# A change to a kernel

A Trainium2 kernel in raw Bass. Each change is traced through the code before it is run; then its result is given, and at the end why.

## The inputs

From the reference program:

~~~python
kernel_name = 'mk_adaln_d1_jaxref_r8_610ca8'
~~~

The reference program's inputs, by name, type and shape:

~~~text
L0_attn_hidden_states: float32 [1, 1024, 512]
L0_attn_scales_q: float32 [4, 4096]
L0_attn_scales_k: float32 [4, 1024]
L0_attn_scales_v: float32 [4, 1024]
L0_attn_scales_o: float32 [32, 512]
L0_attn_qw_q: int32 [512, 4096]
L0_attn_qw_k: int32 [512, 1024]
L0_attn_qw_v: int32 [512, 1024]
L0_attn_qw_o: int32 [4096, 512]
L0_ffn_W_gate: float16 [1792, 512]
L0_ffn_W_up: float16 [1792, 512]
L0_ffn_W_down: float16 [512, 1792]
L0_c: float32 [1, 512]
L0_wmod: float32 [512, 3072]
~~~

## The kernel

This version passes the check below. Parts that the changes do not touch are left out, as marked.

~~~python
from contextlib import ExitStack
from concourse import mybir
ALU = mybir.AluOpType
ACT = mybir.ActivationFunctionType
AX = mybir.AxisListType
F32 = mybir.dt.float32
F32R = mybir.dt.float32r
BF16 = mybir.dt.bfloat16
F16 = mybir.dt.float16
I32 = mybir.dt.int32
P = 128
S, H = 1024, 512
NH, NKV, HD = 32, 8, 128
HPG = NH // NKV
M = 1792
KT = H // P
ST = S // P
QB = 512
NB = S // QB
TPB = QB // P
# ... lines 21 to 23 left out
JWK, JWV, JWQ, JWO = 0, 1, 2, 2 + HPG
SCALE = float(HD) ** -0.5
EPS = 1e-5
# ... lines 27 to 29 left out
def f32(ap):
    return ap.bitcast(F32)
class Allocator:
    def __init__(self, nc, ctx):
        self.nc, self.ctx = nc, ctx
    def sbuf(self, name, shape, dt=F32):
        return self.ctx.enter_context(self.nc.sbuf_tensor(name, shape, dt))
# ... lines 37 to 40 left out
    def psum(self, name, shape, dt=F32):
        return self.ctx.enter_context(self.nc.psum_tensor(name, shape, dt))
    def sem(self, name):
        return self.ctx.enter_context(self.nc.semaphore(name))
class Normalise:
    def __init__(self, al, tag, x, xn, z, shift, scale1, ident, hT_hi, hT_lo):
        self.x, self.xn, self.z, self.shift, self.scale1 = x, xn, z, shift, scale1
        self.ident, self.hT_hi, self.hT_lo = ident, hT_hi, hT_lo
# ... lines 49 to 52 left out
    def use(self, banks, columns=None):
        self.banks = banks
        if columns is not None:
            self.stats, self.mv, self.var, self.std, self.rstd, self.fix = columns
    def tokens_dve(self, dve, b):
        x, mv, var, std, rstd, fix = self.x, self.mv, self.var, self.std, self.rstd, self.fix
        tiles, half = range(b * TPB, (b + 1) * TPB), slice(b * TPB, (b + 1) * TPB)
        for i in tiles:
            dve.bn_stats(self.stats[:, i, :], x[:, i, :]).then_inc(self.stats_done, 1)
        for i in tiles:
            dve.wait_ge(self.stats_done, i + 1)
            dve.bn_aggr(mv[:, i, :], self.stats[:, i, :]).then_inc(self.aggr_done, 1)
        dve.wait_ge(self.aggr_done, (b + 1) * TPB)
        dve.tensor_scalar(var[:, half], mv[:, half, 1], EPS, None, ALU.add).then_inc(self.var_done, 1)
        step = 5 * b
        dve.wait_ge(self.std_done, b + 1)
        dve.reciprocal(rstd[:, half], std[:, half]).then_inc(self.rstd_done, 1)
        dve.wait_ge(self.rstd_done, step + 1)
        dve.tensor_tensor(fix[:, half], rstd[:, half], rstd[:, half], ALU.mult).then_inc(self.rstd_done, 1)
        dve.wait_ge(self.rstd_done, step + 2)
        dve.tensor_tensor(fix[:, half], fix[:, half], var[:, half], ALU.mult).then_inc(self.rstd_done, 1)
        dve.wait_ge(self.rstd_done, step + 3)
        dve.tensor_scalar(fix[:, half], fix[:, half], -0.5, 1.5, ALU.mult, ALU.add).then_inc(self.rstd_done, 1)
        dve.wait_ge(self.rstd_done, step + 4)
        dve.tensor_tensor(rstd[:, half], rstd[:, half], fix[:, half], ALU.mult).then_inc(self.rstd_done, 1)
        dve.wait_ge(self.rstd_done, step + 5)
        for i in tiles:
            dve.tensor_scalar(self.xn[:, i, :], x[:, i, :], mv[:, i, 0:1], rstd[:, i:i + 1],
                              ALU.subtract, ALU.mult).then_inc(self.xn_done, 1)
    def root_act(self, act, b):
        half = slice(b * TPB, (b + 1) * TPB)
        act.wait_ge(self.var_done, b + 1)
        act.activation(self.std[:, half], self.var[:, half], ACT.Sqrt).then_inc(self.std_done, 1)
    def piece_pe(self, pe, n):
        b, kt = n // KT, n % KT
        if kt == 0:
            pe.wait_ge(self.xn_done, (b + 1) * TPB)
        banks = len(self.banks)
        if n >= banks:
            pe.wait_ge(self.modulated, n - banks + 1)
        for t in range(TPB):
            mm = pe.transpose(self.banks[n % banks][:, t * P:(t + 1) * P],
                              self.xn[:, b * TPB + t, kt * P:(kt + 1) * P], self.ident[:, :])
        mm.then_inc(self.turned, 1)
    def piece_act(self, act, n):
        b, kt = n // KT, n % KT
        act.wait_ge(self.turned, n + 1)
        if n >= 2:
            act.wait_ge(self.lo_done, n - 1)
        act.activation(self.z[:, n % 2, :], self.banks[n % len(self.banks)], ACT.Identity,
                       bias=self.shift[:, kt:kt + 1], scale=self.scale1[:, kt:kt + 1]).then_inc(self.modulated, 1)
        act.wait_ge(self.modulated, n + 1)
        act.copy(self.hT_hi[:, kt, b * QB:(b + 1) * QB], self.z[:, n % 2, :]).then_inc(self.hi_done, 1)
    def piece_lo(self, eng, n):
        b, kt = n // KT, n % KT
        c = slice(b * QB, (b + 1) * QB)
        eng.wait_ge(self.hi_done, n + 1)
        eng.tensor_tensor(self.hT_lo[:, kt, c], self.z[:, n % 2, :], f32(self.hT_hi[:, kt, c]),
                          ALU.subtract).then_inc(self.lo_done, 1)
def chunks_of(n):
    b, t = n // (HPG * TPB), n % TPB
    first = n if b == 0 else HPG * TPB + 2 * (n - HPG * TPB)
    width = b * TPB + t + 1
    return [(first + k, TPB * k, min(TPB, width - TPB * k)) for k in range(b + 1)]
# ... lines 117 to 125 left out
def attention_phase(nc, hT_hi, hT_lo, acc, ident, masks, kT_hi, kT_lo, pT_hi, pT_lo, x, z2, norm2, gates, mod_cols, raw,
# ... lines 127 to 130 left out
    with ctx:
        al = Allocator(nc, ctx)
        sbuf, psum, sem = al.sbuf, al.psum, al.sem
        cosT, sinT = sbuf("cosT", [P, S]), sbuf("sinT", [P, S])
        v_hi, v_lo = sbuf("v_hi", [P, ST, HD], F32R), sbuf("v_lo", [P, ST, HD], F32R)
        kv_parts = [al.sbuf_shared(n, [P, KT, HD], [P, H]) for n in ("wk_hi", "wk_lo", "wv_hi", "wv_lo")]
        q_parts = [[al.sbuf_shared(f"wq_{n}{h}", [P, KT, HD], [P, H]) for n in ("hi", "lo")] for h in range(HPG)]
        (wk_hi, wk_lo, wv_hi, wv_lo), kv_places = [x[0] for x in kv_parts], [x[1] for x in kv_parts]
        wq_hi, wq_lo = [x[0][0] for x in q_parts], [x[1][0] for x in q_parts]
# ... lines 140 to 144 left out
        qT_hi, qT_lo = sbuf("qT_hi", [P, 2, QB], F32R), sbuf("qT_lo", [P, 2, QB], F32R)
        swapped, roped = sbuf("swapped", [P, QB]), sbuf("roped", [P, QB])
        cosed, sined = gates[:, 0, :], gates[:, 1, :]
        probs = sbuf("probs", [P, 2, S])
        vT = probs[:, 0, :]
        roped_k = sbuf("roped_k", [P, NB, QB])
        (ctx_hi, w_shift), (ctx_lo, w_scale1) = (al.sbuf_shared(n, [P, HPG, QB]) for n in ("ctx_hi", "ctx_lo"))
        ctx_full = sbuf("ctx_full", [P, QB])
        r_spread = z2
        neg_max = sbuf("neg_max", [P, 2])
        mod_sign, mod_mag = sbuf("mod_sign", [P, 2 * KT]), sbuf("mod_mag", [P, 2 * KT])
        row_sum = sbuf("row_sum", [P, 2, TPB])
        row_recip = sbuf("row_recip", [P, 2, TPB])
        ps = psum("ps", [P, 8, 512])
# ... lines 159 to 182 stand in the diff
        gate_ready, gate_copied = sem("gate_ready"), sem("gate_copied")
        residual_scaled = [sem("residual_scaled_pool"), sem("residual_scaled_dve")]
        residual_added = [sem(f"residual_added{b}") for b in range(NB)]
        tables_loaded = sem("tables_loaded")
        w_loaded = [sem("w_loaded0"), sem("w_loaded1")]
        w_dequant, w_hi_done, w_lo_done = sem("w_dequant"), sem("w_hi_done"), sem("w_lo_done")
        k_proj, k_swapped, k_cos, k_sin, k_roped, k_hi_done, k_lo_done = (
            sem(n) for n in ("k_proj", "k_swapped", "k_cos", "k_sin", "k_roped", "k_hi_done", "k_lo_done"))
        v_proj, v_copied, v_turned, v_hi_done, v_lo_done = (
            sem(n) for n in ("v_proj", "v_copied", "v_turned", "v_hi_done", "v_lo_done"))
        q_proj, q_swapped, q_cos, q_sin, q_roped, q_hi_done, q_lo_done = (
            sem(n) for n in ("q_proj", "q_swapped", "q_cos", "q_sin", "q_roped", "q_hi_done", "q_lo_done"))
        scores_ready, min_ready, probs_ready = sem("scores_ready"), sem("min_ready"), sem("probs_ready")
        turn_ready, turn_hi, turn_lo = sem("turn_ready"), sem("turn_hi"), sem("turn_lo")
        recip_ready, r_turned, r_copied = sem("recip_ready"), sem("r_turned"), sem("r_copied")
        ctx_ready, ctx_scaled, ctx_hi_done, ctx_lo_done = (
            sem(n) for n in ("ctx_ready", "ctx_scaled", "ctx_hi_done", "ctx_lo_done"))
        out_ready, out_added = sem("out_ready"), sem("out_added")
# ... lines 201 to 209 left out
        def jobs_in(g, u, last):
            before = sum(len(x) for x in JOBS_IN[:u])
            jobs = []
            for i, k in enumerate(JOBS_IN[u]):
# ... lines 214 to 220 left out
        def out_tile(g, u, t, first):
            if u == 0:
                return None if first else (1, t, g * ST - TPB + t, CTX)
            if (u - OUT_AT, t) in OUT_SLOTS:
                i = OUT_SLOTS.index((u - OUT_AT, t))
                return 0, i, g * ST + i, PROJ
# ... lines 227 to 237 left out
        def w_parts(k):
            if k == JWK:
                hi, lo = wk_hi, wk_lo
            elif k == JWV:
                hi, lo = wv_hi, wv_lo
            elif k < JWO:
                hi, lo = wq_hi[k - JWQ], wq_lo[k - JWQ]
            else:
                return wo_hi[k - JWO][:, :], wo_lo[k - JWO][:, :]
            return hi[:, :, :].rearrange("p t n -> p (t n)"), lo[:, :, :].rearrange("p t n -> p (t n)")
# ... lines 248 to 253 left out
        def wait_bank(eng, g, kind, number):
            at = USES.index((kind, number))
            if at < 2 and g == 0:
                return
            before, k = USES[at - 2]
            gb = g if at >= 2 else g - 1
            if before == "T":
                eng.wait_ge(turn_lo, gb * CHUNKS + k + 1)
            else:
                eng.wait_ge(r_copied, gb * UNITS + k + 1)
        def chunk(bank, nj):
            return TURN[bank][:, 0:nj * P].rearrange("p (j q) -> p j q", q=P)
# ... lines 266 to 271 stand in the diff
            eng.wait_ge(scaled, count)
            eng.tensor_tensor(acc[:, i, :], acc[:, i, :], x[:, i, :], ALU.add).then_inc(done, 1)
        @block.sync
        def _(sp):
            def load_job(g, k, slot):
                sp.dma_start(w_int[:, slot, :], wjobs[g, k]).then_inc(w_loaded[slot], 16)
                sp.dma_start(w_scale[:, slot, :], sjobs[g, k].partition_broadcast(P)).then_inc(w_loaded[slot], 16)
            def load_x(b, loaded):
                sp.dma_start(x[:, b * TPB:(b + 1) * TPB, :],
                             x_dram[b * QB:(b + 1) * QB, :].rearrange("(t p) n -> p t n", p=P)).then_inc(loaded[b], 16)
            def load_mod2(j):
                col, places, _ = MOD2[j]
                for kt in range(KT):
                    sp.dma_start(places[kt][:, :], wmod_dram[kt * P:(kt + 1) * P, col * H:(col + 1) * H])\
# ... lines 286 to 294 stand in the diff
            load_x(1, x_loaded)
            for k in range(1, AHEAD):
                if k >= 2:
                    sp.wait_ge(w_dequant, k - 1)
                load_job(0, k, k % 2)
                if k == 1:
                    sp.dma_start(cosT[:, :], cos_dram).then_inc(tables_loaded, 16)
                    sp.dma_start(sinT[:, :], sin_dram).then_inc(tables_loaded, 16)
            for g, k, number, slot in all_jobs(0, False)[:2]:
                sp.wait_ge(w_dequant, number - 1)
                load_job(g, k, slot)
            def body(g, first, last):
# ... lines 307 to 309 left out
                for u in range(UNITS):
# ... lines 311 to 314 left out
                    if last and u in MOD2_LOAD:
                        j = MOD2_LOAD.index(u)
                        if j == 0:
                            sp.wait_ge(v_proj, NKV * NB)
                        elif j == 1:
                            sp.wait_ge(mod2_sums, KT)
                        else:
                            sp.wait_ge(q_proj, g * UNITS + HPG + 2 * (j - 1))
                        load_mod2(j)
                if last:
                    sp.wait_ge(ctx_ready, NKV * UNITS)
                    for b in range(NB):
# ... lines 327 to 332 left out
        def _(pool):
            pool.memset(ones[:, :], 1.0).then_inc(ones_ready, 1)
            def w_lo(number, k, slot):
                hi, lo = w_parts(k)
                pool.wait_ge(w_hi_done, number + 1)
                pool.tensor_tensor(lo, w_full[:, slot, :], f32(hi), ALU.subtract).then_inc(w_lo_done, 1)
            def q_add(unit):
                pool.wait_ge(q_sin, unit + 1)
                pool.tensor_tensor(roped[:, :], cosed, sined, ALU.add).then_inc(q_roped, 1)
            def ctx_lo_part(g, u):
# ... lines 343 to 354 stand in the diff
            pool.memset(f32(pT_lo[:, 7, 2 * P:3 * P]), 0.0).then_inc(ctx_lo_done, 1)
            for k in (4, 5):
                w_lo(k, k, k % 2)
            q_add(0)
            pool.memset(acc[:, :, :], 0.0).then_inc(out_added, 1)
            def body(g, first, last):
                for u in range(UNITS):
                    if not (last and u == UNITS - 1):
                        pool.wait_ge(q_lo_done, g * UNITS + u + 1)
                        q_add(g * UNITS + u + 1)
                    for w in range(UNITS):
                        if ctx_split_slot(w)[0] == u:
                            ctx_lo_part(g, w)
                    for _, k, number, slot in jobs_in(g, u, last):
                        w_lo(number, k, slot)
                ctx_lo_part(g, UNITS - 2)
                if last:
# ... lines 372 to 381 left out
                    pool.wait_ge(norm2.lo_done, 2)
                    for n in range(2, KT):
                        norm2.piece_lo(pool, n)
            over_groups(body)
        @block.scalar
        def _(act):
            def w_hi(number, k, slot):
                act.wait_ge(w_dequant, number + 1)
                act.copy(w_parts(k)[0], w_full[:, slot, :]).then_inc(w_hi_done, 1)
            def swap_halves(src):
                act.copy(swapped[0:64, :], src[64:128, :])
                return act.copy(swapped[64:128, :], src[0:64, :])
            def q_swap(unit, src):
                act.wait_ge(q_proj, unit + 1)
                swap_halves(src).then_inc(q_swapped, 1)
            def q_hi(unit, u):
                act.wait_ge(q_roped, unit + 1)
                act.copy(qT_hi[:, u % 2, :], roped[:, :]).then_inc(q_hi_done, 1)
            def turn(g, n):
                for c, j0, nj in chunks_of(n):
                    act.wait_ge(turn_ready, g * CHUNKS + c + 1)
                    act.copy(turned_parts(n, j0, nj)[0], chunk(bank_of("T", c), nj)).then_inc(turn_hi, 1)
            def r_copy(g, u):
# ... lines 405 to 407 left out
                act.copy(r_spread[:, u % 2, :], TURN[bank_of("R", u)]).then_inc(r_copied, 1)
            def ctx_hi_part(g, u):
# ... lines 410 to 412 left out
                act.copy(ctx_hi[:, u % HPG, :], ctx_full[:, :]).then_inc(ctx_hi_done, 1)
            def k_swap(g, half):
                act.wait_ge(k_proj, g * NB + half + 1)
                if half:
                    act.wait_ge(k_sin, g * NB + half)
                swap_halves(KEYS[half]).then_inc(k_swapped, 1)
            def k_hi(g, half):
                act.wait_ge(k_roped, g * NB + half + 1)
                act.copy(kT_hi[:, half * QB:(half + 1) * QB], roped_k[:, half, :]).then_inc(k_hi_done, 1)
            def v_copy(g, half):
                act.wait_ge(v_proj, g * NB + half + 1)
                act.copy(vT[:, half * QB:(half + 1) * QB], VALUES[half]).then_inc(v_copied, 1)
            def v_hi_part(g):
                act.wait_ge(v_turned, g + 1)
# ... lines 427 to 457 stand in the diff
                    width = (u // HPG * TPB + t + 1) * P
                    more = not (last and u == UNITS - 1)
                    if t == 0 and more:
                        q_swap(g * UNITS + u + 1, PROJ)
                    if n >= 2:
                        turn(g, n - 2)
                    if u and t == 2:
                        r_copy(g, u - 1)
                    act.wait_ge(min_ready, g * TILES + n + 1)
                    act.activation(probs[:, n % 2, 0:width], SCORES[n % 2][:, 0:width], ACT.Exp,
                                   bias=neg_max[:, n % 2:n % 2 + 1], scale=-1.0,
                                   accum_out=row_sum[:, u % 2, t:t + 1]).then_inc(probs_ready, 1)
                    if t == 1 and more:
                        q_hi(g * UNITS + u + 1, u + 1)
# ... lines 472 to 475 left out
                    if 2 <= t < 2 + len(jobs):
                        _, k, number, slot = jobs[t - 2]
                        w_hi(number, k, slot)
                ctx_hi_part(g, UNITS - 2)
                if not last:
                    k_swap(g + 1, 0)
                    k_swap(g + 1, 1)
                turn(g, TILES - 2)
                if not last:
                    k_hi(g + 1, 0)
                    v_copy(g + 1, 0)
                turn(g, TILES - 1)
                r_copy(g, UNITS - 1)
                if not last:
                    k_hi(g + 1, 1)
                    v_copy(g + 1, 1)
# ... lines 492 to 494 left out
                else:
                    for j in range(2):
                        act.wait_ge(gate_ready, j + 1)
                        act.copy(gates[:, j, :], GATE_ROWS[j]).then_inc(gate_copied, 1)
                    norm2.root_act(act, 0)
                    for n in range(KT):
                        norm2.piece_act(act, n)
# ... lines 502 to 504 left out
        def _(dve):
            def dequant(g, k, number, slot, count):
                dve.wait_ge(w_loaded[slot], count * 32)
                if not (isinstance(number, int) and number < 2):
                    dve.wait_ge(w_lo_done, number - 1)
                dve.scalar_tensor_tensor(out=w_full[:, slot, :], in0=w_int[:, slot, :], scalar=-ZERO,
                                         in1=w_scale[:, slot, :], op0=ALU.add, op1=ALU.mult).then_inc(w_dequant, 1)
            def q_rope(unit, u, src, first=False):
                c = slice(u // HPG * QB, (u // HPG + 1) * QB)
                dve.wait_ge(q_swapped, unit + 1)
                if not first:
                    dve.wait_ge(q_roped, unit)
                dve.scalar_tensor_tensor(out=cosed, in0=src, scalar=-SCALE, in1=cosT[:, c],
                                         op0=ALU.mult, op1=ALU.mult).then_inc(q_cos, 1)
                dve.scalar_tensor_tensor(out=sined, in0=swapped[:, :], scalar=-SCALE, in1=sinT[:, c],
                                         op0=ALU.mult, op1=ALU.mult).then_inc(q_sin, 1)
            def q_lo_part(unit, u):
                dve.wait_ge(q_hi_done, unit + 1)
                dve.tensor_tensor(qT_lo[:, u % 2, :], roped[:, :], f32(qT_hi[:, u % 2, :]),
                                  ALU.subtract).then_inc(q_lo_done, 1)
            def k_rope(g, half):
# ... lines 526 to 528 left out
                dve.tensor_tensor(roped_k[:, half, :], KEYS[half], cosT[:, c], ALU.mult).then_inc(k_cos, 1)
                if not isinstance(g, int) or g:
                    dve.wait_ge(q_roped, g * UNITS + 1)
                dve.tensor_tensor(sined, swapped[:, :], sinT[:, c], ALU.mult).then_inc(k_sin, 1)
                dve.wait_ge(k_cos, i)
                dve.wait_ge(k_sin, i)
                dve.tensor_tensor(roped_k[:, half, :], roped_k[:, half, :], sined, ALU.add).then_inc(k_roped, 1)
                dve.wait_ge(k_roped, i)
            def k_lo_part(g, half):
                c = slice(half * QB, (half + 1) * QB)
                dve.wait_ge(k_hi_done, g * NB + half + 1)
                dve.tensor_tensor(kT_lo[:, c], roped_k[:, half, :], f32(kT_hi[:, c]),
                                  ALU.subtract).then_inc(k_lo_done, 1)
            def v_lo_part(g):
                dve.wait_ge(v_hi_done, g + 1)
                dve.tensor_tensor(v_lo[:, :, :].rearrange("p t d -> p (t d)"), VTURN,
                                  f32(v_hi[:, :, :].rearrange("p t d -> p (t d)")), ALU.subtract).then_inc(v_lo_done, 1)
            def turn(g, n):
                for c, j0, nj in chunks_of(n):
                    hi, lo = turned_parts(n, j0, nj)
                    dve.wait_ge(turn_hi, g * CHUNKS + c + 1)
                    dve.tensor_tensor(lo, chunk(bank_of("T", c), nj), f32(hi), ALU.subtract).then_inc(turn_lo, 1)
            def recip(g, u):
# ... lines 552 to 554 left out
                dve.reciprocal(row_recip[:, u % 2, :], row_sum[:, u % 2, :]).then_inc(recip_ready, 1)
            def ctx_scale(g, u):
# ... lines 557 to 559 left out
                dve.tensor_tensor(ctx_full[:, :], CTX, r_spread[:, u % 2, :], ALU.mult).then_inc(ctx_scaled, 1)
            def out_add(number, tile, src):
                dve.wait_ge(out_ready, number + 1)
                dve.tensor_tensor(acc[:, tile, :], src, acc[:, tile, :], ALU.add).then_inc(out_added, 1)
            def weigh(rows, kt, total, sums, count):
                if kt == 0:
                    dve.tensor_scalar(total, rows, c_silu[:, kt:kt + 1], None, ALU.mult).then_inc(sums, 1)
                else:
                    dve.wait_ge(sums, count)
                    dve.scalar_tensor_tensor(out=total, in0=rows, scalar=c_silu[:, kt:kt + 1], in1=total,
                                             op0=ALU.mult, op1=ALU.add).then_inc(sums, 1)
            def mod2_sum(j, kt):
                _, places, total = MOD2[j]
                dve.wait_ge(mod2_loaded[j], 16 * KT)
                weigh(places[kt][:, :], kt, total, mod2_sums, j * KT + kt)
            def mod2_columns():
                gates, rest = slice(0, 2 * KT), slice(2 * KT, 3 * KT)
                dve.wait_ge(mod2_ready, 1)
                dve.tensor_scalar(mod_sign[:, :], PROJ[:, gates], 0.0, 2.0, ALU.is_ge, ALU.mult).then_inc(mod2_steps, 1)
                dve.tensor_scalar(mod_mag[:, :], PROJ[:, gates], -1.0, None, ALU.mult).then_inc(mod2_steps, 1)
                dve.tensor_copy(mod_cols[:, rest], PROJ[:, rest]).then_inc(mod2_steps, 1)
                dve.tensor_scalar(mod_cols[:, 3 * KT:4 * KT], PROJ[:, 3 * KT:4 * KT], 1.0, None,
                                  ALU.add).then_inc(mod2_steps, 1)
                dve.wait_ge(mod2_steps, 4)
                dve.tensor_tensor(mod_mag[:, :], mod_mag[:, :], PROJ[:, gates], ALU.max).then_inc(mod2_steps, 1)
                dve.wait_ge(mod2_steps, 5)
                dve.tensor_scalar(mod_mag[:, :], mod_mag[:, :], 0.25, None, ALU.max).then_inc(mod2_steps, 1)
# ... lines 587 to 623 stand in the diff
                    u, t = n // TPB, n % TPB
                    width = (u // HPG * TPB + t + 1) * P
                    more = not (last and u == UNITS - 1)
                    if t == 0 and u:
                        recip(g, u - 1)
                    dve.wait_ge(scores_ready, g * TILES + n + 1)
                    dve.tensor_reduce(neg_max[:, n % 2:n % 2 + 1], SCORES[n % 2][:, 0:width], AX.X,
                                      ALU.min).then_inc(min_ready, 1)
                    if pending is not None:
                        b, i, number, bank = pending
                        if first and number == 0:
                            dve.wait_ge(out_added, 1)
                        out_add(number, b * TPB + i, bank)
                    pending = out_tile(g, u, t, first)
                    if t == 0 and more:
                        q_rope(g * UNITS + u + 1, (u + 1) % UNITS, PROJ)
                    if t == 2 and more:
                        q_lo_part(g * UNITS + u + 1, u + 1)
                    jobs = jobs_in(g, u, last)
                    if 1 <= t < 1 + len(jobs):
                        gj, k, number, slot = jobs[t - 1]
                        before = sum(len(x) for x in JOBS_IN[:u]) + t - 1
                        dequant(gj, k, number, slot, AHEAD // 2 + g * (JOBS // 2) + before // 2 + 1)
# ... lines 647 to 666 left out
                dve.tensor_tensor(ctx_lo[:, HPG - 1, :], ctx_full[:, :], f32(ctx_hi[:, HPG - 1, :]),
                                  ALU.subtract).then_inc(ctx_lo_done, 1)
# ... lines 669 to 691 left out
        def _(pe):
            def projected(out, w_hi, w_lo, b, tiles=range(KT)):
                c = slice(b * QB, (b + 1) * QB)
                for kt in tiles:
                    pe.matmul(out, w_hi[:, kt, :], hT_hi[:, kt, c], start=(kt == 0), stop=False)
                    pe.matmul(out, w_hi[:, kt, :], hT_lo[:, kt, c], start=False, stop=False)
                    mm = pe.matmul(out, w_lo[:, kt, :], hT_hi[:, kt, c], start=False, stop=(kt == KT - 1))
                return mm
            def scores(g, n):
# ... lines 701 to 705 left out
                if n == 0:
                    pe.wait_ge(k_lo_done, (g + 1) * NB)
# ... lines 708 to 717 left out
            def turn(g, n):
                pe.wait_ge(probs_ready, g * TILES + n + 1)
                for c, j0, nj in chunks_of(n):
# ... lines 721 to 724 left out
                    for j in range(nj):
                        mm = pe.transpose(TURN[bank_of("T", c)][:, j * P:(j + 1) * P],
                                          probs[:, n % 2, (j0 + j) * P:(j0 + j + 1) * P], ident[:, :])
                    mm.then_inc(turn_ready, 1)
            def turn_recips(g, u):
                pe.wait_ge(recip_ready, g * UNITS + u + 1)
                wait_bank(pe, g, "R", u)
                for t in range(TPB):
                    mm = pe.transpose(TURN[bank_of("R", u)][:, t * P:(t + 1) * P],
                                      row_recip[:, u % 2, t:t + 1].to_broadcast([P, P]), ident[:, :])
                mm.then_inc(r_turned, 1)
            def times_v(g, u, side):
# ... lines 737 to 743 left out
                c = slice(side * 2 * P, (side + 1) * 2 * P)
                tiles = b * TPB + 2 * side + 2
                for j in range(tiles):
                    at = j + TPB * (1 - b)
                    pe.matmul(CTX[:, c], v_hi[:, j, :], pT_hi[:, at, c], start=(j == 0), stop=False)
                    pe.matmul(CTX[:, c], v_hi[:, j, :], pT_lo[:, at, c], start=False, stop=False)
                    mm = pe.matmul(CTX[:, c], v_lo[:, j, :], pT_hi[:, at, c], start=False, stop=(j == tiles - 1))
                if side == 1:
                    mm.then_inc(ctx_ready, 1)
            def project_out(tt, out):
                q = slice(tt * P, (tt + 1) * P)
                for h in range(HPG):
                    pe.matmul(out, ctx_hi[:, h, q], wo_hi[h][:, :], start=(h == 0), stop=False)
                    pe.matmul(out, ctx_hi[:, h, q], wo_lo[h][:, :], start=False, stop=False)
                    mm = pe.matmul(out, ctx_lo[:, h, q], wo_hi[h][:, :], start=False, stop=(h == HPG - 1))
                mm.then_inc(out_ready, 1)
            def keys(g):
                for half in range(NB):
                    projected(KEYS[half], wk_hi, wk_lo, half).then_inc(k_proj, 1)
            def values(g, half):
                if half == 0 and not (isinstance(g, int) and g == 0):
                    pe.wait_ge(probs_ready, g * TILES)
                projected(VALUES[half], wv_hi, wv_lo, half).then_inc(v_proj, 1)
            def turn_values(g):
                pe.wait_ge(v_copied, (g + 1) * NB)
                for j in range(ST):
                    mm = pe.transpose(VTURN[:, j * P:(j + 1) * P], vT[:, j * P:(j + 1) * P], ident[:, :])
                mm.then_inc(v_turned, 1)
            def mod_columns(out, sums, ready):
                for j, rows in enumerate(sums):
                    for kt in range(KT):
# ... lines 775 to 798 stand in the diff
            pe.wait_ge(w_lo_done, AHEAD)
            pe.wait_ge(ctx_lo_done, 1)
            scores(0, 0)
            def output(g, u, t, first):
                tile = out_tile(g, u, t, first)
                if tile is not None:
                    b, i, number, bank = tile
                    if i == 0:
                        pe.wait_ge(ctx_lo_done, 1 + (g * UNITS + HPG if b == 0 else g * UNITS))
# ... lines 808 to 812 left out
            def queries(g, u, t, last):
                quarters = q_quarters(u, t, last)
                if quarters:
                    w = (u + 2) % UNITS
                    if quarters[0] == 0:
# ... lines 818 to 821 left out
                        if u + 2 >= UNITS:
                            k = JWQ + w % HPG
                            number = [x[2] for x in all_jobs(g, last) if x[1] == k][0]
                            pe.wait_ge(w_lo_done, number + 1)
                    mm = projected(PROJ, wq_hi[w % HPG], wq_lo[w % HPG], w // HPG, quarters)
                    if quarters[-1] == KT - 1:
                        mm.then_inc(q_proj, 1)
            def body(g, first, last):
                for n in range(TILES):
# ... lines 831 to 840 left out
                    if u:
                        output(g, u, t, first)
# ... lines 843 to 863 left out
                else:
# ... lines 865 to 867 left out
                    for j in range(2):
                        for kt in range(KT):
                            col = mod_cols[:, j * KT + kt:j * KT + kt + 1]
                            mm = pe.matmul(GATE_ROWS[j][:, kt * P:(kt + 1) * P], col.to_broadcast([P, P]), ident[:, :],
# ... lines 872 to 880 left out
def ffn_phase(nc, hT_hi, hT_lo, x, norm2, gate, raw, loaded, ffn_dram, out_dram):
    ctx = ExitStack()
    with ctx:
        al = Allocator(nc, ctx)
        sbuf, psum, sem = al.sbuf, al.psum, (lambda n: al.sem("ffn_" + n))
# ... lines 886 to 891 left out
        ps = psum("ffn_ps", [P, 8, 512])
        gu_cast, down_cast, gate_up, silued, product, hi_done, lo_done, down = (
# ... lines 894 to 898 left out
        def over_steps(eng, body, first=0, after=None):
# ... lines 900 to 974 left out
        def _(pe):
            for n in range(KT, NB * KT):
                norm2.piece_pe(pe, n)
            def project(b, i, s):
# ... lines 979 to 985 left out
                for a in range(2):
                    for kt in range(KT):
                        pe.matmul(ps[:, 2 * s + a, :], w_gu[s][:, a * KT + kt, :], hT_hi[:, kt, c],
                                  start=(kt == 0), stop=False)
                        mm = pe.matmul(ps[:, 2 * s + a, :], w_gu[s][:, a * KT + kt, :], hT_lo[:, kt, c],
                                       start=False, stop=(kt == KT - 1))
                mm.then_inc(gate_up, 1)
            def project_down(m, s, first=False, last=False):
                pe.wait_ge(lo_done, m + 1)
                for t in range(TPB):
                    q = slice(t * P, (t + 1) * P)
                    pe.matmul(ps[:, 4 + t, :], mid_hi[s][:, q], w_down[s][:, :], start=first, stop=False)
                    mm = pe.matmul(ps[:, 4 + t, :], mid_lo[s][:, q], w_down[s][:, :], start=False, stop=last)
                mm.then_inc(down, 1)
            def body(b, i, s):
# ... lines 1001 to 1004 left out
                first = isinstance(i, int) and i == 0
# ... lines 1006 to 1013 left out
def build(nc, x, wmod, c, wjobs, sjobs, ffn, cos, sin, ident_dram, masks_dram, r_scratch, out):
    ctx = ExitStack()
    with ctx:
        al = Allocator(nc, ctx)
        hT_hi, hT_lo = al.sbuf("hT_hi", [P, KT, S], F32R), al.sbuf("hT_lo", [P, KT, S], F32R)
        acc = al.sbuf("acc", [P, ST, H])
        ident = al.sbuf("ident", [P, P])
        masks = al.sbuf("masks", [P, 2, P], BF16)
        mod_cols = al.sbuf("mod_cols", [P, 4 * KT])
        gates, z2 = al.sbuf("gates", [P, 2, H]), al.sbuf("z2", [P, 2, QB])
# ... lines 1024 to 1078 left out
~~~

## The check

Each version is built for the chip and then run in the instruction-level simulator with its race detector on. The run must end, and the outputs must be finite and agree with the reference within bounds. A version can fail by a data race, a semaphore race, a deadlock, NaN or inf, wrong values, a read of memory that it has not written, or a refusal by the build. The simulator fills memory that was never written with NaN and refuses most reads of bytes that still belong to an earlier tile.

## Change 1, to the kernel above

~~~diff
--- before.py
+++ after.py
@@ -159,24 +159,29 @@
         SCORES = [ps[:, 0:2, :].rearrange("p a n -> p (a n)"), ps[:, 2:4, :].rearrange("p a n -> p (a n)")]
         TURN, CTX, PROJ = [ps[:, 4, :], ps[:, 5, :]], ps[:, 6, :], ps[:, 7, :]
         xn = acc
-        z = probs[:, 0, :].rearrange("p (a n) -> p a n", n=QB)
         mod1_rows = probs[:, 1, :].rearrange("p (a n) -> p a n", n=H)
         c_col, c_silu, ones = sbuf("c_col", [P, KT]), sbuf("c_silu", [P, KT]), sbuf("ones", [P, 1])
         mod1 = sbuf("mod1", [P, 2 * KT])
         columns = [sbuf("ln_" + n, [P, ST, k] if k else [P, ST])
                    for n, k in (("stats", 6), ("mv", 2), ("var", 0), ("std", 0), ("rstd", 0), ("fix", 0))]
-        norm = Normalise(al, "n1_", x, xn, z, mod1[:, 0:KT], mod1[:, KT:2 * KT], ident, hT_hi, hT_lo)
-        norm.use(TURN, columns)
+        ln_stats, ln_mv, ln_rstd = columns[0], columns[1], columns[4]
+        PIECES = [TURN[0], TURN[1], ps[:, 1, :], ps[:, 3, :]]
+        PIECE_Z = [probs[:, 0, 0:QB], probs[:, 0, QB:S], z2[:, 0, :], z2[:, 1, :]]
         norm2.use(TURN, columns)
         MOD2 = [(2, kv_places, roped_k[:, 0, :]),
                 (5, kv_places, roped_k[:, 1, :]),
                 (3, q_places[0], w_scale[:, 0, :]),
                 (4, q_places[1], w_scale[:, 1, :])]
         MOD2_LOAD, MOD2_SUM = (0, 3, 4, 5), (2, 4, 6, 7)
-        c_loaded, consts_loaded, wmod_loaded = sem("c_loaded"), sem("consts_loaded"), sem("wmod_loaded")
+        c_loaded, consts_loaded = sem("c_loaded"), sem("consts_loaded")
+        shift_loaded, scale_loaded = sem("shift_loaded"), sem("scale_loaded")
+        n1_stats, n1_aggr, n1_rstd, n1_xn, n1_turned = (
+            sem("n1_" + n) for n in ("stats", "aggr", "rstd", "xn", "turned"))
+        n1_z, n1_hi, n1_lo_even, n1_lo_odd = (sem("n1_" + n) for n in ("z", "hi", "lo_even", "lo_odd"))
+        scale_sums = sem("scale_sums")
         x_loaded = [sem(f"x_loaded{b}") for b in range(NB)]
         silu_done, ones_ready = sem("silu_done"), sem("ones_ready")
-        mod1_sums, mod1_ready, mod1_copied = sem("mod1_sums"), sem("mod1_ready"), sem("mod1_copied")
+        shift_sums, mod1_ready, mod1_copied = sem("shift_sums"), sem("mod1_ready"), sem("mod1_copied")
         mod2_loaded = [sem(f"mod2_loaded{j}") for j in range(len(MOD2))]
         mod2_sums, mod2_ready, mod2_steps = sem("mod2_sums"), sem("mod2_ready"), sem("mod2_steps")
         x_again = [sem(f"x_again{b}") for b in range(NB)]
@@ -266,6 +271,13 @@
         KEYS, VALUES = [ps[:, 0, :], ps[:, 1, :]], [ps[:, 2, :], ps[:, 3, :]]
         GATE_ROWS = [PROJ, TURN[1]]
         VTURN = ps[:, 4:6, :].rearrange("p a n -> p (a n)")
+        def piece_at(n):
+            return n % KT, slice(n // KT * QB, (n // KT + 1) * QB)
+        def piece_lo(eng, n, done):
+            kt, c = piece_at(n)
+            eng.wait_ge(n1_z, n + 1)
+            eng.wait_ge(n1_hi, n + 1)
+            eng.tensor_tensor(hT_lo[:, kt, c], PIECE_Z[n % KT], f32(hT_hi[:, kt, c]), ALU.subtract).then_inc(done, 1)
         def gate_tile(eng, i, scaled):
             eng.tensor_tensor(acc[:, i, :], acc[:, i, :], gates[:, 0, :], ALU.mult).then_inc(scaled, 1)
         def add_x(eng, i, scaled, count, done):
@@ -286,9 +298,9 @@
                         .then_inc(mod2_loaded[j], 16)
             sp.dma_start(c_col[:, :], c_dram).then_inc(c_loaded, 16)
             load_x(0, x_loaded)
-            for j, w in enumerate((w_shift, w_scale1)):
+            for j, (w, loaded) in enumerate(((w_shift, shift_loaded), (w_scale1, scale_loaded))):
                 sp.dma_start(w[:, :, :], wmod_dram[:, j * H:(j + 1) * H].rearrange("(t p) n -> p t n", p=P))\
-                    .then_inc(wmod_loaded, 16)
+                    .then_inc(loaded, 16)
             sp.dma_start(ident[:, :], ident_dram).then_inc(consts_loaded, 16)
             sp.dma_start(masks[:, :, :], masks_dram).then_inc(consts_loaded, 16)
             load_job(0, 0, 0)
@@ -343,12 +355,28 @@
                 pool.wait_ge(ctx_hi_done, g * UNITS + u + 1)
                 pool.tensor_tensor(ctx_lo[:, u % HPG, :], ctx_full[:, :], f32(ctx_hi[:, u % HPG, :]),
                                    ALU.subtract).then_inc(ctx_lo_done, 1)
+            def rstd(b):
+                half = slice(b * TPB, (b + 1) * TPB)
+                pool.wait_ge(n1_aggr, (b + 1) * TPB)
+                pool.tensor_scalar(ln_rstd[:, half], ln_mv[:, half, 1], EPS, -0.5, ALU.add, ALU.pow).then_inc(n1_rstd, 1)
+            rstd(0)
+            pool.wait_ge(silu_done, 1)
+            pool.wait_ge(shift_loaded, 16)
+            pool.tensor_scalar(mod1_rows[:, 0, :], w_shift[:, 0, :], c_silu[:, 0:1], None, ALU.mult).then_inc(shift_sums, 1)
+            for kt in range(1, KT):
+                pool.wait_ge(shift_sums, kt)
+                pool.scalar_tensor_tensor(out=mod1_rows[:, 0, :], in0=w_shift[:, kt, :], scalar=c_silu[:, kt:kt + 1],
+                                          in1=mod1_rows[:, 0, :], op0=ALU.mult, op1=ALU.add).then_inc(shift_sums, 1)
             w_lo(0, 0, 0)
-            for n in range(KT):
-                norm.piece_lo(pool, n)
-            for k in (1, 2, 3):
-                w_lo(k, k, k % 2)
-            pool.wait_ge(norm.lo_done, NB * KT)
+            rstd(1)
+            piece_lo(pool, 0, n1_lo_even)
+            piece_lo(pool, 2, n1_lo_even)
+            w_lo(1, 1, 1)
+            w_lo(2, 2, 0)
+            piece_lo(pool, 4, n1_lo_even)
+            piece_lo(pool, 6, n1_lo_even)
+            w_lo(3, 3, 1)
+            pool.wait_ge(n1_lo_odd, KT)
             pool.memset(f32(pT_hi[:, 5, 0:P]), 0.0)
             pool.memset(f32(pT_lo[:, 5, 0:P]), 0.0)
             pool.memset(f32(pT_hi[:, 7, 2 * P:3 * P]), 0.0)
@@ -427,31 +455,33 @@
                 act.copy(v_hi[:, :, :].rearrange("p t d -> p (t d)"), VTURN).then_inc(v_hi_done, 1)
             act.wait_ge(c_loaded, 16)
             act.activation(c_silu[:, :], c_col[:, :], ACT.Silu).then_inc(silu_done, 1)
-            norm.root_act(act, 0)
+            def piece_hi(n):
+                kt, c = piece_at(n)
+                act.wait_ge(n1_turned, n + 1)
+                act.activation(hT_hi[:, kt, c], PIECES[n % KT], ACT.Identity, bias=mod1[:, kt:kt + 1],
+                               scale=mod1[:, KT + kt:KT + kt + 1]).then_inc(n1_hi, 1)
             w_hi(0, 0, 0)
             act.wait_ge(mod1_copied, 2)
             for n in range(KT):
-                if n == 2:
-                    norm.root_act(act, 1)
-                norm.piece_act(act, n)
+                piece_hi(n)
             w_hi(1, 1, 1)
-            norm.piece_act(act, KT)
-            norm.piece_act(act, KT + 1)
             w_hi(2, 2, 0)
-            norm.piece_act(act, KT + 2)
-            norm.piece_act(act, KT + 3)
+            for n in range(KT, NB * KT):
+                piece_hi(n)
+            k_swap(0, 0)
             w_hi(3, 3, 1)
-            k_swap(0, 0)
             k_hi(0, 0)
+            act.wait_ge(n1_lo_even, KT)
+            act.wait_ge(n1_lo_odd, KT)
+            v_copy(0, 0)
+            q_swap(0, CTX)
+            w_hi(4, 4, 0)
+            q_hi(0, 0)
             k_swap(0, 1)
-            w_hi(4, 4, 0)
+            w_hi(5, 5, 1)
             k_hi(0, 1)
-            w_hi(5, 5, 1)
-            v_copy(0, 0)
             v_copy(0, 1)
-            q_swap(0, CTX)
             v_hi_part(0)
-            q_hi(0, 0)
             def body(g, first, last):
                 for n in range(TILES):
                     u, t = n // TPB, n % TPB
@@ -587,37 +617,66 @@
                 dve.wait_ge(mod2_steps, 6)
                 dve.scalar_tensor_tensor(out=mod_cols[:, gates], in0=mod_sign[:, :], scalar=-1.0, in1=mod_mag[:, :],
                                          op0=ALU.add, op1=ALU.mult).then_inc(mod2_steps, 1)
-            dve.wait_ge(x_loaded[0], 16)
-            norm.tokens_dve(dve, 0)
+            def token_sums(b):
+                dve.wait_ge(x_loaded[b], 16)
+                for i in range(b * TPB, (b + 1) * TPB):
+                    dve.bn_stats(ln_stats[:, i, :], x[:, i, :]).then_inc(n1_stats, 1)
+                for i in range(b * TPB, (b + 1) * TPB):
+                    dve.wait_ge(n1_stats, i + 1)
+                    dve.bn_aggr(ln_mv[:, i, :], ln_stats[:, i, :]).then_inc(n1_aggr, 1)
+            def tokens(b):
+                dve.wait_ge(n1_rstd, b + 1)
+                for i in range(b * TPB, (b + 1) * TPB):
+                    dve.tensor_scalar(xn[:, i, :], x[:, i, :], ln_mv[:, i, 0:1], ln_rstd[:, i:i + 1],
+                                      ALU.subtract, ALU.mult).then_inc(n1_xn, 1)
+            def piece_z(n):
+                kt = n % KT
+                dve.wait_ge(n1_turned, n + 1)
+                if n >= KT:
+                    if n % 2:
+                        dve.wait_ge(n1_lo_odd, (n - KT) // 2 + 1)
+                    else:
+                        dve.wait_ge(n1_lo_even, (n - KT) // 2 + 1)
+                dve.tensor_scalar(PIECE_Z[n % KT], PIECES[n % KT], mod1[:, KT + kt:KT + kt + 1], mod1[:, kt:kt + 1],
+                                  ALU.mult, ALU.add).then_inc(n1_z, 1)
+            token_sums(0)
+            tokens(0)
+            dve.wait_ge(silu_done, 1)
+            dve.wait_ge(scale_loaded, 16)
+            for kt in range(KT):
+                weigh(w_scale1[:, kt, :], kt, mod1_rows[:, 1, :], scale_sums, kt)
             dequant(0, 0, 0, 0, 1)
-            dve.wait_ge(silu_done, 1)
-            dve.wait_ge(wmod_loaded, 32)
-            for kt in range(KT):
-                for j, w in enumerate((w_shift, w_scale1)):
-                    weigh(w[:, kt, :], kt, mod1_rows[:, j, :], mod1_sums, 2 * kt + j - 1)
-            dve.wait_ge(mod1_ready, 1)
+            token_sums(1)
+            dve.wait_ge(mod1_ready, 2)
             dve.tensor_copy(mod1[:, 0:KT], CTX[:, 0:KT]).then_inc(mod1_copied, 1)
             dve.tensor_scalar(mod1[:, KT:2 * KT], CTX[:, KT:2 * KT], 1.0, None, ALU.add).then_inc(mod1_copied, 1)
-            dve.wait_ge(x_loaded[1], 16)
-            norm.tokens_dve(dve, 1)
+            dve.wait_ge(mod1_copied, 2)
+            piece_z(0)
+            piece_z(1)
+            piece_z(2)
+            piece_lo(dve, 1, n1_lo_odd)
+            piece_z(3)
+            piece_lo(dve, 3, n1_lo_odd)
             dequant(0, 1, 1, 1, 1)
-            dve.wait_ge(norm.lo_done, KT)
-            norm.piece_lo(dve, KT)
+            tokens(1)
             dequant(0, 2, 2, 0, 2)
-            norm.piece_lo(dve, KT + 1)
-            norm.piece_lo(dve, KT + 2)
+            dve.wait_ge(tables_loaded, 32)
+            for n in (KT, KT + 1):
+                piece_z(n)
+            piece_lo(dve, KT + 1, n1_lo_odd)
+            for n in (KT + 2, KT + 3):
+                piece_z(n)
+            piece_lo(dve, KT + 3, n1_lo_odd)
             dequant(0, 3, 3, 1, 2)
-            norm.piece_lo(dve, KT + 3)
-            dve.wait_ge(tables_loaded, 32)
             k_rope(0, 0)
             k_lo_part(0, 0)
             dequant(0, 4, 4, 0, 3)
+            q_rope(0, 0, CTX, first=True)
+            q_lo_part(0, 0)
+            dequant(0, 5, 5, 1, 3)
             k_rope(0, 1)
             k_lo_part(0, 1)
-            dequant(0, 5, 5, 1, 3)
-            q_rope(0, 0, CTX, first=True)
             v_lo_part(0)
-            q_lo_part(0, 0)
             def body(g, first, last):
                 pending = None
                 for n in range(TILES):
@@ -775,24 +834,45 @@
                         mm = pe.matmul(out[:, j * KT + kt:j * KT + kt + 1], rows[:, kt * P:(kt + 1) * P], ones[:, :],
                                        start=True, stop=True)
                 mm.then_inc(ready, 1)
+            def pieces(b):
+                pe.wait_ge(n1_xn, (b + 1) * TPB)
+                for n in range(b * KT, (b + 1) * KT):
+                    kt = n % KT
+                    if b:
+                        pe.wait_ge(n1_hi, n - KT + 1)
+                        pe.wait_ge(n1_z, n - KT + 1)
+                    for t in range(TPB):
+                        mm = pe.transpose(PIECES[kt][:, t * P:(t + 1) * P], xn[:, b * TPB + t, kt * P:(kt + 1) * P],
+                                          ident[:, :])
+                    mm.then_inc(n1_turned, 1)
+            def wait_piece(n):
+                if n % 2:
+                    pe.wait_ge(n1_lo_odd, n // 2 + 1)
+                else:
+                    pe.wait_ge(n1_lo_even, n // 2 + 1)
+            pe.wait_ge(consts_loaded, 32)
+            pieces(0)
             pe.wait_ge(ones_ready, 1)
-            pe.wait_ge(mod1_sums, 2 * KT)
-            mod_columns(CTX, [mod1_rows[:, j, :] for j in range(2)], mod1_ready)
-            pe.wait_ge(consts_loaded, 32)
-            for n in range(KT + 2):
-                norm.piece_pe(pe, n)
+            pe.wait_ge(shift_sums, KT)
+            mod_columns(CTX[:, 0:KT], [mod1_rows[:, 0, :]], mod1_ready)
+            pe.wait_ge(scale_sums, KT)
+            mod_columns(CTX[:, KT:2 * KT], [mod1_rows[:, 1, :]], mod1_ready)
             pe.wait_ge(w_lo_done, 1)
-            pe.wait_ge(norm.lo_done, KT)
-            projected(KEYS[0], wk_hi, wk_lo, 0).then_inc(k_proj, 1)
-            for n in range(KT + 2, NB * KT):
-                norm.piece_pe(pe, n)
-            pe.wait_ge(norm.lo_done, NB * KT)
-            projected(KEYS[1], wk_hi, wk_lo, 1).then_inc(k_proj, 1)
+            for kt in range(KT):
+                wait_piece(kt)
+                mm = projected(KEYS[0], wk_hi, wk_lo, 0, [kt])
+            mm.then_inc(k_proj, 1)
+            pieces(1)
             pe.wait_ge(w_lo_done, 2)
             values(0, 0)
+            pe.wait_ge(w_lo_done, 3)
+            pe.wait_ge(mod1_copied, 2)
+            projected(CTX, wq_hi[0], wq_lo[0], 0).then_inc(q_proj, 1)
+            for kt in range(KT):
+                wait_piece(KT + kt)
+                mm = projected(KEYS[1], wk_hi, wk_lo, 1, [kt])
+            mm.then_inc(k_proj, 1)
             values(0, 1)
-            pe.wait_ge(w_lo_done, 3)
-            projected(CTX, wq_hi[0], wq_lo[0], 0).then_inc(q_proj, 1)
             pe.wait_ge(w_lo_done, 4)
             projected(PROJ, wq_hi[1], wq_lo[1], 0).then_inc(q_proj, 1)
             turn_values(0)
~~~

### Trace

1. The diff, in order.
 - Names: `norm` and its `z` go. `PIECES` = banks 4, 5, 1, 3. `PIECE_Z` = the two halves of `probs[:,0]` and the two rows of `z2`. New `n1_*`, `shift_*`, `scale_*` semaphores.
 - Helpers `piece_at` and `piece_lo`.
 - SP: the `w_shift` and `w_scale1` loads get one semaphore each.
 - Pool: `rstd(b)` by `ALU.pow`, shift sums, even `piece_lo`, `w_lo(0..3)` reordered. The following `w_lo(4)`, `w_lo(5)`, `q_add(0)` are context.
 - ACT: `piece_hi` straight from PSUM. The order of `w_hi`, `q_swap`, `q_hi`, `k_swap`, `k_hi`, `v_copy` changes.
 - DVE: `token_sums`, `tokens`, `piece_z`, odd `piece_lo`. The q rope and `dequant(5)` move before `k_rope(0, 1)`.
 - PE: `pieces(b)`, split `mod_columns`, per-kt key projections, and q0 projection before `KEYS[1]`.

2. Loads. Each new semaphore receives one DMA of 16 and is awaited at 16: `shift_loaded` by Pool, `scale_loaded` by DVE. Per the Trainium skill's DMA page, the full 16 means the data landed. `c_silu` is guarded by `silu_done` on both readers. Closed.

3. Statistics. `bn_stats` is awaited per tile, `bn_aggr` increments `n1_aggr` to 4 and then 8. Pool `rstd(0)` waits 4 and writes `ln_rstd[:, 0:4]`; `tokens(0)` waits `n1_rstd` 1. For b = 1 the counts are 8 and 2. Operands are SBUF, so Pool may touch them. (var + EPS)^-0.5 is the wanted value. `columns[0]`, `[1]`, `[4]` are stats, mv, rstd. This closes.

4. Modulation sums. Pool: kt = 0 increments to 1, kt = 1 waits 1, kt = 3 waits 3, ending at 4. DVE `weigh(..., scale_sums, kt)` has the same counts. The two rows of `mod1_rows` are disjoint. PE waits 4 on each, writes CTX, `mod1_ready` reaches 2. DVE waits 2, copies both parts and waits `mod1_copied` 2; ACT also waits 2. Every byte of `mod1` is written before it is read.

5. Pieces, first round. Transposes 0 to 3 go to banks 4, 5, 1, 3 and raise `n1_turned` to 4. `piece_hi(n)` and `piece_z(n)` both wait only `n1_turned`, n + 1. Is their simultaneous read of one bank ordered? Nothing printed orders it, and the Trainium skill's PSUM page says even read against read by two engines collides on the chip. Whether the simulator's detector reports two reads is not given, so this remains a possible fault.

6. Second round of buffers. `pieces(1)` waits `n1_hi` and `n1_z` n - 3 for n = 4..7, so bank reuse by transposes is covered. `piece_z(4)` waits `n1_lo_even` 1 (piece 0), `piece_z(5)` waits `n1_lo_odd` 1, `piece_z(6)` waits even 2, `piece_z(7)` waits odd 2. Each z slot is free when rewritten.

7. Key projections. `KEYS[0]` is bank 0, unused by pieces. `VALUES[0]` is bank 2. `KEYS[1]` is bank 1, which is also piece 6's bank. Its first matmul waits `wait_piece(4)`, that is `n1_lo_even` 3, which implies only hi 5 and z 5. Piece 6 is read at hi 7 and z 7. Does the q0 projection before it supply the order? It waits `w_lo_done` 3 and `mod1_copied` 2, both reachable before piece 6 is read. So the write has no semaphore path from those reads; the intervening matmuls only give it time. Another possible race. `VALUES[1]`, bank 3, comes after `wait_piece(7)` and is safe.

8. Start-up waits up to `w_hi(4)`. Pool: `w_lo(0)` needs `w_hi(0)`, first on ACT after silu and `dequant(0)`. Then `piece_lo` 0 and 2, `w_lo(1)`, `w_lo(2)`, `piece_lo` 4 and 6. ACT does `w_hi(1)`, `w_hi(2)`, `piece_hi` 4..7, `k_swap(0, 0)`, `w_hi(3)`. DVE `dequant(3)` waits `w_lo_done` 2, reachable. Then Pool does `w_lo(3)` and waits `n1_lo_odd` 4, reached by DVE's `piece_lo(7)`. No cycle so far.

9. ACT continues: `k_hi(0, 0)`, the two lo waits of 4, `v_copy(0, 0)`, `q_swap(0, CTX)`, `w_hi(4, 4, 0)`, `q_hi(0, 0)`, `k_swap(0, 1)`, `w_hi(5, 5, 1)`. `dequant(4)` waits `w_lo_done` 3 and precedes DVE's q rope, so `w_hi(4)` is met. `q_hi(0, 0)` runs `act.wait_ge(q_roped, unit + 1)`, so `q_roped` must be 1.

10. Who increments `q_roped`? In the printed code `q_add` on Pool: `pool.wait_ge(q_sin, unit + 1)`, then the add with `.then_inc(q_roped, 1)`. Where does `q_add(0)` stand? In the unchanged context: `for k in (4, 5): w_lo(k, k, k % 2)`, then `q_add(0)`. So Pool must first complete `w_lo(5, 5, 1)`, which runs `pool.wait_ge(w_hi_done, 6)`.

11. Can `w_hi_done` reach 6? `w_hi` 0 to 4 give 5. The sixth is `w_hi(5, 5, 1)` on ACT, placed after `q_hi(0, 0)`. ACT waits `q_roped` 1 from Pool; Pool waits `w_hi_done` 6 from ACT. ScalarE and GpSimd queues are strict FIFO by the Trainium skill's TensorE page, so neither later instruction can pass the wait ahead of it. In the old order `w_hi(5, 5, 1)` stood before `q_hi(0, 0)`, which kept this open.

12. DVE has a matching hold: `q_lo_part(0, 0)` waits `q_hi_done` 1 before `dequant(0, 5, 5, 1, 3)`, and `w_hi(5)` waits `w_dequant` 6. So even the input of job 5 is not produced until q unit 0 is rounded, which needs `q_add(0)`. The cycle exists twice, through ACT order and through DVE order. PE cannot break it, as it never increments `q_roped` or `w_hi_done`.

13. Weighing. The collision of step 5 and the missing order of step 7 occur earlier in the program but depend on what the detector compares. The cycle of steps 10 to 12 is reached on every schedule before the group loop starts. The forecast is a hang with ACT at `q_roped` >= 1, Pool at `w_hi_done` >= 6 and DVE at `q_hi_done` >= 1, with a reported PSUM race as the main alternative.

Verdict before the run: it deadlocks (chance of passing: 2 in 100).

### Result

The version was refused by the build.

~~~text
AssertionError: tensor_scalar on nc.gpsimd: op0=add and op1=pow must each be one of bypass, add, subtract, mult, max, min, is_equal, is_gt, is_ge, is_le, is_lt, the Pool engine's TENSOR_SCALAR op set (neuron-cc: NCC_IXCG966 "Instruction engine check failed (Pool)"; a bit-vector op pair is a Vector-engine-only form there, NCC_IBIR766). not_equal and the bit-vector ops run on nc.vector.tensor_scalar; divide, pow, mod and abs_max on neither engine's tensor_scalar
  line 1111, in build: attention_phase(nc, hT_hi, hT_lo, acc, ident, masks, kT_hi, kT_lo, pT_hi, pT_lo, x_place, z2, norm2, gates,
  line 344, in attention_phase: @block.gpsimd
  line 362, in _: rstd(0)
  line 361, in rstd: pool.tensor_scalar(ln_rstd[:, half], ln_mv[:, half, 1], EPS, -0.5, ALU.add, ALU.pow).then_inc(n1_rstd, 1)
~~~

## Trying a fix

The build refuses `rstd(0)`: `pool.tensor_scalar` gets `ALU.add, ALU.pow`; op0 is in Pool's set, op1 is not. The message says neither engine's `tensor_scalar` takes `pow`, so moving the line to DVE cannot help. Change 1 set this off by replacing square root, reciprocal and correction with one power; step 3 checked only its value. The repair must supply the root from supported operations: Pool adds `EPS`, ACT takes `Sqrt`, DVE inverts and corrects, as before. `root(1)` must precede `w_hi(2, 2, 0)`, because `dequant(0, 2, 2, 0, 2)` follows `tokens(1)`.

Hidden behind the refusal, steps 5, 7 and 10 to 12 remain. `q_add(0)` moves before `w_lo(5, 5, 1)`, `piece_z` follows `piece_hi`, and `KEYS[1]` waits for piece 6's readers.

~~~diff
--- before.py
+++ after.py
@@ -165,5 +165,5 @@
         columns = [sbuf("ln_" + n, [P, ST, k] if k else [P, ST])
                    for n, k in (("stats", 6), ("mv", 2), ("var", 0), ("std", 0), ("rstd", 0), ("fix", 0))]
-        ln_stats, ln_mv, ln_rstd = columns[0], columns[1], columns[4]
+        ln_stats, ln_mv, ln_var, ln_std, ln_rstd, ln_fix = columns
         PIECES = [TURN[0], TURN[1], ps[:, 1, :], ps[:, 3, :]]
         PIECE_Z = [probs[:, 0, 0:QB], probs[:, 0, QB:S], z2[:, 0, :], z2[:, 1, :]]
@@ -176,6 +176,6 @@
         c_loaded, consts_loaded = sem("c_loaded"), sem("consts_loaded")
         shift_loaded, scale_loaded = sem("shift_loaded"), sem("scale_loaded")
-        n1_stats, n1_aggr, n1_rstd, n1_xn, n1_turned = (
-            sem("n1_" + n) for n in ("stats", "aggr", "rstd", "xn", "turned"))
+        n1_stats, n1_aggr, n1_var, n1_std, n1_rstd, n1_xn, n1_turned = (
+            sem("n1_" + n) for n in ("stats", "aggr", "var", "std", "rstd", "xn", "turned"))
         n1_z, n1_hi, n1_lo_even, n1_lo_odd = (sem("n1_" + n) for n in ("z", "hi", "lo_even", "lo_odd"))
         scale_sums = sem("scale_sums")
@@ -359,5 +359,5 @@
                 half = slice(b * TPB, (b + 1) * TPB)
                 pool.wait_ge(n1_aggr, (b + 1) * TPB)
-                pool.tensor_scalar(ln_rstd[:, half], ln_mv[:, half, 1], EPS, -0.5, ALU.add, ALU.pow).then_inc(n1_rstd, 1)
+                pool.tensor_scalar(ln_var[:, half], ln_mv[:, half, 1], EPS, None, ALU.add).then_inc(n1_var, 1)
             rstd(0)
             pool.wait_ge(silu_done, 1)
@@ -382,7 +382,7 @@
             pool.memset(f32(pT_hi[:, 7, 2 * P:3 * P]), 0.0)
             pool.memset(f32(pT_lo[:, 7, 2 * P:3 * P]), 0.0).then_inc(ctx_lo_done, 1)
-            for k in (4, 5):
-                w_lo(k, k, k % 2)
+            w_lo(4, 4, 0)
             q_add(0)
+            w_lo(5, 5, 1)
             pool.memset(acc[:, :, :], 0.0).then_inc(out_added, 1)
             def body(g, first, last):
@@ -461,5 +461,11 @@
                 act.activation(hT_hi[:, kt, c], PIECES[n % KT], ACT.Identity, bias=mod1[:, kt:kt + 1],
                                scale=mod1[:, KT + kt:KT + kt + 1]).then_inc(n1_hi, 1)
+            def root(b):
+                half = slice(b * TPB, (b + 1) * TPB)
+                act.wait_ge(n1_var, b + 1)
+                act.activation(ln_std[:, half], ln_var[:, half], ACT.Sqrt).then_inc(n1_std, 1)
+            root(0)
             w_hi(0, 0, 0)
+            root(1)
             act.wait_ge(mod1_copied, 2)
             for n in range(KT):
@@ -626,5 +632,16 @@
                     dve.bn_aggr(ln_mv[:, i, :], ln_stats[:, i, :]).then_inc(n1_aggr, 1)
             def tokens(b):
-                dve.wait_ge(n1_rstd, b + 1)
+                half, step = slice(b * TPB, (b + 1) * TPB), 5 * b
+                dve.wait_ge(n1_std, b + 1)
+                dve.reciprocal(ln_rstd[:, half], ln_std[:, half]).then_inc(n1_rstd, 1)
+                dve.wait_ge(n1_rstd, step + 1)
+                dve.tensor_tensor(ln_fix[:, half], ln_rstd[:, half], ln_rstd[:, half], ALU.mult).then_inc(n1_rstd, 1)
+                dve.wait_ge(n1_rstd, step + 2)
+                dve.tensor_tensor(ln_fix[:, half], ln_fix[:, half], ln_var[:, half], ALU.mult).then_inc(n1_rstd, 1)
+                dve.wait_ge(n1_rstd, step + 3)
+                dve.tensor_scalar(ln_fix[:, half], ln_fix[:, half], -0.5, 1.5, ALU.mult, ALU.add).then_inc(n1_rstd, 1)
+                dve.wait_ge(n1_rstd, step + 4)
+                dve.tensor_tensor(ln_rstd[:, half], ln_rstd[:, half], ln_fix[:, half], ALU.mult).then_inc(n1_rstd, 1)
+                dve.wait_ge(n1_rstd, step + 5)
                 for i in range(b * TPB, (b + 1) * TPB):
                     dve.tensor_scalar(xn[:, i, :], x[:, i, :], ln_mv[:, i, 0:1], ln_rstd[:, i:i + 1],
@@ -632,5 +649,5 @@
             def piece_z(n):
                 kt = n % KT
-                dve.wait_ge(n1_turned, n + 1)
+                dve.wait_ge(n1_hi, n + 1)
                 if n >= KT:
                     if n % 2:
@@ -869,4 +886,5 @@
             pe.wait_ge(mod1_copied, 2)
             projected(CTX, wq_hi[0], wq_lo[0], 0).then_inc(q_proj, 1)
+            pe.wait_ge(n1_z, KT + 3)
             for kt in range(KT):
                 wait_piece(KT + kt)
~~~

The power is gone, and every replacement operation has the form the passing kernel used. `root(1)` needs only `token_sums(1)` and Pool's sum, both reachable. Pool now adds q unit 0 before waiting for job 5, which opens the cycle. `n1_z` 7 orders both reads of bank 1 before `KEYS[1]`. The main risks are a refusal of `pool.scalar_tensor_tensor`, which the build had not reached, and an ordering that rests on left-out lines. Chance of passing: 72 in 100.

The patched version was refused by the build.

~~~text
ValueError: I-333: Engine Pool is invalid for TensorScalarPtr instruction. Must be DVE. A scalar_tensor_tensor runs only on the Vector engine (DVE), and the compiler refuses the program. Use nc.vector.scalar_tensor_tensor
  line 1173, in kernel: build(nc, aps["x"], aps["wmod"], aps["c"], aps["wjobs"], aps["sjobs"], aps["ffn"], aps["cos"], aps["sin"],
  line 1129, in build: attention_phase(nc, hT_hi, hT_lo, acc, ident, masks, kT_hi, kT_lo, pT_hi, pT_lo, x_place, z2, norm2, gates,
  line 344, in attention_phase: @block.gpsimd
  line 368, in _: pool.scalar_tensor_tensor(out=mod1_rows[:, 0, :], in0=w_shift[:, kt, :], scalar=c_silu[:, kt:kt + 1],
~~~

### A second try, on top of the first

The first fault is gone: the build now passes `rstd(0)` and stops later, at a fault which that refusal hid. The first patch had left this call standing. Line 368 is the shift sum of change 1: `pool.scalar_tensor_tensor`, called for `kt` = 1 to 3. The message says that this form runs only on DVE. The `kt` = 0 call above it, a `pool.tensor_scalar` with the same pointer, passed. The trace counted these sums in step 4 but not the engine's instruction set.

Keeping the sums on Pool needs two supported instructions: scale `w_shift[:, kt, :]` in place, then `tensor_tensor` adds it. Each increments `shift_sums`, so the add for `kt` waits 2 * `kt`, and PE waits 7 instead of 4. No other printed Pool call has this form.

~~~diff
--- before.py
+++ after.py
@@ -365,7 +365,8 @@
             pool.tensor_scalar(mod1_rows[:, 0, :], w_shift[:, 0, :], c_silu[:, 0:1], None, ALU.mult).then_inc(shift_sums, 1)
             for kt in range(1, KT):
-                pool.wait_ge(shift_sums, kt)
-                pool.scalar_tensor_tensor(out=mod1_rows[:, 0, :], in0=w_shift[:, kt, :], scalar=c_silu[:, kt:kt + 1],
-                                          in1=mod1_rows[:, 0, :], op0=ALU.mult, op1=ALU.add).then_inc(shift_sums, 1)
+                pool.tensor_scalar(w_shift[:, kt, :], w_shift[:, kt, :], c_silu[:, kt:kt + 1], None,
+                                   ALU.mult).then_inc(shift_sums, 1)
+                pool.wait_ge(shift_sums, 2 * kt)
+                pool.tensor_tensor(mod1_rows[:, 0, :], mod1_rows[:, 0, :], w_shift[:, kt, :], ALU.add).then_inc(shift_sums, 1)
             w_lo(0, 0, 0)
             rstd(1)
@@ -871,5 +872,5 @@
             pieces(0)
             pe.wait_ge(ones_ready, 1)
-            pe.wait_ge(shift_sums, KT)
+            pe.wait_ge(shift_sums, 2 * KT - 1)
             mod_columns(CTX[:, 0:KT], [mod1_rows[:, 0, :]], mod1_ready)
             pe.wait_ge(scale_sums, KT)
~~~

The counts are 1 after `kt` = 0, then 2 and 3, 4 and 5, 6 and 7. Each add thus waits for its product and for the earlier sum, and PE reads only the finished row. The in-place product needs no further space, and no other printed line reads `w_shift` before `ctx_hi` takes its bytes. What remains is that the simulator has not yet run the reordered start-up, so a race or a wait in left-out lines could still show. Chance of passing: 77 in 100.

The patched version passed the check.

The pass confirms that the replaced power and shift sums build and agree with the reference; the version was not run on a chip. The patch cures both refusals but moves the root off Pool. The `piece_z`, `KEYS[1]` and `q_add(0)` hunks were never tested alone; the first orders the two reads of one bank that step 5 names as a collision on the chip. "every replacement operation has the form the passing kernel used": its printed EPS add was on DVE. `root(1)` also waits behind `w_lo(0, 0, 0)`. Step 3 had checked counts and memory too, not "only its value".

## Why change 1 failed

Two rules decide the case, both taken from the build's messages: an engine accepts an instruction only if it has that instruction form, and within the form only the listed ops. The list of ops refused change 1, and the form refused the first patched version. Neither memory, counts nor timing enters. Before the change the root went through `tokens_dve` and `root_act`, and the shift sums through `weigh` on DVE, so neither rule was touched.

On a chip. The build refuses this version, so no program exists and nothing reaches a chip.

The trace in hindsight. Step 3 went wrong. It quotes "(var + EPS)^-0.5 is the wanted value" and "Operands are SBUF, so Pool may touch them", then closes. It tested counts, memory and arithmetic and assumed that the engine has the operation. The printed kernel gave cause to ask: it used `ACT.Sqrt`, `reciprocal` and a correction step, and no printed line used `pow`. Step 4 made the same slip with the shift sums, as the second refusal showed.

The cycle of steps 10 to 12 follows from the code but was not run. The patched version lacks it, because `q_add(0)` now stands before `w_lo(5, 5, 1)`.

Step 5's simultaneous read of one piece is gone, since `piece_z` now waits for `n1_hi`. Step 7's missing order on bank 1 is supplied by `n1_z` at `KT + 3`. Neither was run unmended. Step 13 ranked these later faults without first settling whether the program could be built, so its verdict of a deadlock was not the result.

To carry over. When a change moves arithmetic to another engine or brings in an instruction form, or an ALU op that the engine did not use in that form before, check each new instruction's form and each of its ops against what that engine accepts before tracing waits.
